# A change to a kernel

A Trainium2 kernel in raw Bass. Each change is traced through the code before it is run; then its result is given, and at the end why.

## The inputs

The reference program's inputs, by name, type and shape:

~~~text
x: float32 [8, 256, 1024]
condB_coeff: float32 [8]
itok_B_2_6: int32 [8]
mask_Bx4096x4096_ik1: int32 [8, 1024, 1024]
L0_cond_W: float32 [1024, 1024]
L0_cond_b: float32 [1024]
L1_cond_W_gate: float32 [2752, 1024]
L1_cond_W_up: float32 [2752, 1024]
L1_cond_W_down: float32 [1024, 2752]
L1_cond_A_gate: float32 [1, 16, 16, 1024]
L1_cond_B_gate: float32 [1, 16, 2752, 16]
L1_cond_A_up: float32 [1, 16, 16, 1024]
L1_cond_B_up: float32 [1, 16, 2752, 16]
L1_cond_A_down: float32 [1, 16, 16, 2752]
L1_cond_B_down: float32 [1, 16, 1024, 16]
~~~

## The kernel

This version passes the check below. Lines that stand in the diff are not repeated here, as marked.

~~~python
from contextlib import ExitStack
import numpy as np
import concourse.bass as bass
from concourse import mybir
P = 128
B, S, H, F, ADAPTERS, RANK = 8, 256, 1024, 2752, 16, 16
LORA_SCALE = 0.5
BLOCKS, PAIR = 4, 2
# ... lines 9 to 14 stand in the diff
S0 = HT * PAIR
GU_AT, DN_AT, _at = [], [], S0
for _n in SEGS:
    GU_AT.append(_at)
    DN_AT.append(_at + 2 * _n)
# ... lines 20 to 25 stand in the diff
    f32, f32r, i32 = mybir.dt.float32, mybir.dt.float32r, mybir.dt.int32
    ACT, ALU = mybir.ActivationFunctionType, mybir.AluOpType
    ds = bass.ds
    def row(t, i):
        if isinstance(i, int):
            return t[:, i, :]
# ... lines 32 to 37 stand in the diff
        def sb(name, shape, dt):
            return ctx.enter_context(nc.sbuf_tensor(name, shape, dt))
        def ps(name):
            return ctx.enter_context(nc.psum_tensor(name, [P, T], f32))
        def sem(name):
            return ctx.enter_context(nc.semaphore(name))
        def sems(name, n):
            return [sem(f"{name}{i}") for i in range(n)]
        raw = sb("raw", [P, RING, H], f32)
        raw_i = raw[:, :, :].bitcast(i32)
        hi = sb("hi", [P, RING, H], f32r)
        lo = sb("lo", [P, RING, H], f32r)
        w_in = sb("w_in", [P, 2, H], f32)
        xh = sb("xh", [P, HT, T], f32r)
        xl = sb("xl", [P, HT, T], f32r)
        x1 = sb("x1", [P, HT, T], f32)
        x1h = sb("x1h", [P, HT, T], f32r)
        x1l = sb("x1l", [P, HT, T], f32r)
        acth = sb("acth", [P, max(SEGS), T], f32r)
        actl = sb("actl", [P, max(SEGS), T], f32r)
        work = sb("work", [P, 2, T], f32)
        stage = sb("stage", [P, 2, T], f32)
        b_in = sb("b_in", [COPIES * R2, 2, max(SEGS) * P], f32)
        bd_in = sb("bd_in", [COPIES * R2, H], f32)
        b_w = sb("b_w", [COPIES * R2, RING, P], f32r)
        a_in = sb("a_in", [P, 2 * PAIR, HT, RANK], f32)
        a_w = sb("a_w", [P, HT, 4 * R2], f32r)
        ad_in = sb("ad_in", [P, PAIR, max(SEGS), RANK], f32)
        ad_w = sb("ad_w", [P, max(SEGS), 2 * R2], f32r)
        t_gate = sb("t_gate", [COPIES * R2, T], f32r)
        t_up = sb("t_up", [COPIES * R2, T], f32r)
        t_down = sb("t_down", [COPIES * R2, T], f32r)
        own_sb = sb("own_sb", [2 * R2, T], f32)
        ident_sb = sb("ident_sb", [P, P], f32)
        bias_sb = sb("bias_sb", [P, HT], f32)
        coeff_sb = sb("coeff_sb", [P, B], f32)
        coeff2 = sb("coeff2", [P, B], f32)
        ncoeff = sb("ncoeff", [P, B], f32)
        silu_warm = sb("silu_warm", [P, 1], f32)
        idx_sb = sb("idx_sb", [1, B], i32)
        gate_ps = [ps("gate_ps0"), ps("gate_ps1")]
        up_ps = [ps("up_ps0"), ps("up_ps1")]
        down_ps = [ps("down_ps0"), ps("down_ps1")]
# ... lines 81 to 88 stand in the diff
        w_loaded = sems("w_loaded", 2)
        w_ident = sems("w_ident", 2)
        raw_loaded = sems("raw_loaded", RING)
        sign_ready = sems("sign_ready", RING)
        wc_ready = sems("wc_ready", RING)
        hi_ready = sems("hi_ready", RING)
        lo_ready = sems("lo_ready", RING)
        chunk_used = sems("chunk_used", RING)
        x1h_ready = sems("x1h_ready", 2)
        x1l_ready = sem("x1l_ready")
        a_loaded = sem("a_loaded")
        ah_ready = sem("ah_ready")
        al_ready = sem("al_ready")
        ad_loaded = sem("ad_loaded")
        adh_ready = sem("adh_ready")
        adl_ready = sem("adl_ready")
        b_loaded = sem("b_loaded")
        bd_loaded = sem("bd_loaded")
        t_done = sem("t_done")
        t_low = sem("t_low")
# ... lines 109 to 114 stand in the diff
        acth_ready = sem("acth_ready")
        act_ready = sem("act_ready")
        down_read = sems("down_read", 2)
        out_stored = sems("out_stored", 2)
        block = ctx.enter_context(nc.Block())
        @block.sync
        def _(sp):
            def met():
                sp.wait_ge(idx_in, 16)
            def load_x(blk, k, acts=0):
                met()
                sp.wait_ge(xl_ready[k % 2], (HT // 2) * blk + k // 2)
                if not isinstance(acts, int):
                    sp.wait_ge(act_ready, acts)
                sp.dma_start(work[:, k % 2, :], x[ds(blk * HT + k, 1), :, :].rearrange("a p n -> p (a n)")
                             ).then_inc(x_in[k % 2], 16)
            def load_chunk(blk, at, it, u, src):
                met()
                sp.wait_ge(lo_ready[u], turn(blk, at, it))
                sp.dma_start(raw[:, u, 0:src.shape[-1]], src).then_inc(raw_loaded[u], 16)
            def load_stage0(blk, it, u):
                if u % 2 == 0:
                    o, par = 2 * it + u // 2, u // 2
                    met()
                    sp.wait_ge(wc_ready[u + 1], (HT // 2) * blk + it)
                    sp.dma_start(w_in[:, par, :], w0[ds(o, 1), :, :].rearrange("a p n -> p (a n)")
                                 ).then_inc(w_loaded[par], 16)
                c = S0 * blk + 4 * it + u
                met()
                sp.wait_ge(lo_ready[u], turn(blk, 0, it))
                sp.dma_start(raw_i[:, u, :], mask[ds(c, 1), :, :].rearrange("a p n -> p (a n)")
                             ).then_inc(raw_loaded[u], 16)
            def load_a_down(seg, adapter):
                for b in range(PAIR):
                    src = a_down[ds(adapter[b], 1), :, SEG_AT[seg] * RANK:(SEG_AT[seg] + SEGS[seg]) * RANK]
                    sp.dma_start(ad_in[:, b, 0:SEGS[seg], :].rearrange("p k r -> p (k r)"),
                                 src.rearrange("a p n -> p (a n)")).then_inc(ad_loaded, 16)
            def load_b_gu(seg, adapter):
                lo_f, n = SEG_AT[seg] * P, SEGS[seg] * P
                for q in range(COPIES):
                    for b in range(PAIR):
                        r = q * R2 + b * RANK
                        sp.dma_start(b_in[r:r + RANK, :, 0:n],
                                     b_gu[ds(adapter[b], 1), :, :, lo_f:lo_f + n].rearrange("a r g n -> (a r) g n")
                                     ).then_inc(b_loaded, 16)
            sp.dma_start(idx_sb[:, :], idx).then_inc(idx_in, 16)
# ... lines 161 to 174 stand in the diff
                           for b in range(PAIR)]
                for m, a in enumerate((a_gate, a_up)):
                    for b in range(PAIR):
                        sp.dma_start(a_in[:, PAIR * m + b, :, :].rearrange("p k r -> p (k r)"),
                                     a[ds(adapter[b], 1), :, :].rearrange("a p n -> p (a n)")).then_inc(a_loaded, 16)
                load_a_down(0, adapter)
                load_b_gu(0, adapter)
                with sp.Fori(1, S0 // RING) as it:
                    for u in range(RING):
                        load_stage0(blk, it, u)
                for q in range(COPIES):
                    for b in range(PAIR):
                        r = q * R2 + b * RANK
                        sp.dma_start(bd_in[r:r + RANK, :],
# ... lines 189 to 199 stand in the diff
                            load_chunk(blk, DN_AT[seg], it, u,
                                       wd[ds(4 * it + u, 1), :, cols].rearrange("a p n -> p (a n)"))
                    if seg + 1 < len(SEGS):
                        load_a_down(seg + 1, adapter)
                        load_b_gu(seg + 1, adapter)
                with sp.If(blk < BLOCKS - 1):
                    after = next_block(blk)
                    load_x(after, 0, acts=FT * blk + FT)
                    load_x(after, 1)
                    for u in range(RING):
                        load_stage0(after, 0, u)
                        load_x(after, 2 + u)
                    load_x(after, 6)
                    load_x(after, 7)
        @block.scalar
        def _(act):
            def copy(o, i):
                return nc.scalar.activation(o, i, ACT.Copy)
# ... lines 218 to 224 stand in the diff
                met()
                act.wait_ge(raw_loaded[u], 16 * (turn(blk, 0, it) + 1))
                nc.scalar.activation(raw[:, u, :], raw_i[:, u, :], ACT.Identity, bias=ncoeff[:, ds(b, 1)],
                                     scale=coeff2[:, ds(b, 1)]).then_inc(sign_ready[u], 1)
            def split_stage0(blk, it, u):
                act.wait_ge(wc_ready[u], (S0 // RING) * blk + it + 1)
                act.wait_ge(chunk_used[u], turn(blk, 0, it))
                copy(hi[:, u, :], raw[:, u, :]).then_inc(hi_ready[u], 1)
            def split_gu(blk, seg, it, u):
                f = 2 * it + u // 2
                met()
# ... lines 236 to 242 stand in the diff
                act.wait_ge(chunk_used[u], turn(blk, DN_AT[seg], it))
                if seg == len(SEGS) - 1:
                    h = 4 * it + u
                    copy(b_w[:, u, :], bd_in[:, ds(h * P, P)])
                act.wait_ge(raw_loaded[u], 16 * (turn(blk, DN_AT[seg], it) + 1))
                copy(hi[:, u, 0:n], raw[:, u, 0:n]).then_inc(hi_ready[u], 1)
            def finish_x1(blk, it, u):
                if u % 2 == 0:
                    return
                o, par = 2 * it + u // 2, u // 2
                met()
                act.wait_ge(chunk_used[u], turn(blk, 0, it) + 1)
                nc.scalar.activation(row(x1, o), gate_ps[par][:, :], ACT.Identity, bias=bias_sb[:, ds(o, 1)])
                nc.scalar.activation(row(x1h, o), gate_ps[par][:, :], ACT.Identity, bias=bias_sb[:, ds(o, 1)]
                                     ).then_inc(x1h_ready[par], 1)
            def form_t(blk, which, src, rows, parts):
                act.wait_ge(t_done, 2 * blk + which + 1)
                for par in range(2):
                    act.wait_ge(out_stored[par], 16 * (HT // 2) * blk)
# ... lines 262 to 277 stand in the diff
            with act.Fori(0, BLOCKS) as blk:
                def stage0_step(it, u):
                    if u == RING - 1:
                        act.wait_ge(raw_loaded[0], 16 * (turn(blk, 0, it + 2) + 1))
                    finish_x1(blk, it, u)
                    form_sign(blk, it + 1 + (u + 1) // RING, (u + 1) % RING)
                    split_stage0(blk, it + 1, u)
                with act.Fori(0, S0 // RING - 2) as it:
                    for u in range(RING):
                        stage0_step(it, u)
                it = S0 // RING - 2
                for u in range(RING - 1):
                    stage0_step(it, u)
                finish_x1(blk, it, RING - 1)
                split_stage0(blk, it + 1, RING - 1)
                act.wait_ge(a_loaded, 16 * 2 * PAIR * (blk + 1))
                copy(a_w[:, :, 0:2 * R2].rearrange("p k (m r) -> p k m r", r=RANK),
                     a_in[:, :, :, :].rearrange("p m k r -> p k m r")).then_inc(ah_ready, 1)
                for u in range(RING):
                    if u == 0:
                        act.wait_ge(b_loaded, 16 * COPIES * PAIR * (len(SEGS) * blk + 1))
                    finish_x1(blk, S0 // RING - 1, u)
                    split_gu(blk, 0, 0, u)
                form_t(blk, 0, ta_ps, 2 * R2, [(t_gate, 0), (t_up, R2)])
                for seg, n in enumerate(SEGS):
                    def finish_act(it, u, then):
# ... lines 304 to 316 stand in the diff
                    copy(ad_w[:, 0:n, 0:R2].rearrange("p k (b r) -> p k b r", r=RANK),
                         ad_in[:, :, 0:n, :].rearrange("p b k r -> p k b r")).then_inc(adh_ready, 1)
                    if seg == len(SEGS) - 1:
                        act.wait_ge(bd_loaded, 16 * COPIES * PAIR * (blk + 1))
                    for u in range(RING):
                        finish_act(2 * n // RING - 1, u, lambda: split_down(blk, seg, 0, u))
                    if seg < len(SEGS) - 1:
                        for u in range(RING):
                            split_down(blk, seg, 1, u)
                        act.wait_ge(b_loaded, 16 * COPIES * PAIR * (len(SEGS) * blk + seg + 2))
                        for u in range(RING):
                            split_gu(blk, seg + 1, 0, u)
                    else:
                        form_t(blk, 1, td_ps, R2, [(t_down, 0)])
                        def store(h):
                            par = h % 2
                            act.wait_ge(down_read[par], (3 * HT // 2) * blk + HT + h // 2 + 1)
                            act.dma_start(out[ds(HT * blk + h, 1), :, :].rearrange("a p n -> p (a n)"),
                                          stage[:, par, :]).then_inc(out_stored[par], 16)
# ... lines 336 to 348 stand in the diff
                                split_stage0(after, 0, u)
                            store(RING + u)
            for par in range(2):
                act.wait_ge(out_stored[par], 16 * (HT // 2) * BLOCKS)
        @block.vector
        def _(dve):
            def sub(o, a, b):
# ... lines 356 to 364 stand in the diff
                if u % 2 == 0:
                    dve.wait_ge(w_loaded[par], 16 * (n + 1))
                    tile = w_in[:, par, ds(o * P, P)]
                    add(tile, tile, ident_sb[:, :]).then_inc(w_ident[par], 1)
                    dve.wait_ge(w_ident[par], n + 1)
                dve.wait_ge(sign_ready[u], n + 1)
                add(raw[:, u, :], raw[:, u, :], w_in[:, par, :]).then_inc(wc_ready[u], 1)
            def split_stage0(blk, it, u):
                dve.wait_ge(hi_ready[u], turn(blk, 0, it) + 1)
                sub(lo[:, u, :], raw[:, u, :], hi[:, u, :]).then_inc(lo_ready[u], 1)
            def split_gu(blk, seg, it, u):
                f = 2 * it + u // 2
# ... lines 377 to 383 stand in the diff
                if seg == len(SEGS) - 1:
                    h = 4 * it + u
                    q = slice(R2, 2 * R2)
                    sub(b_w[q, u, :], bd_in[q, ds(h * P, P)], b_w[q, u, :])
                sub(lo[:, u, 0:n], raw[:, u, 0:n], hi[:, u, 0:n]).then_inc(lo_ready[u], 1)
            def finish_x1(blk, it, u):
                if u % 2 == 0:
                    return
                o, par = 2 * it + u // 2, u // 2
                dve.wait_ge(x1h_ready[par], (HT // 2) * blk + it + 1)
                sub(row(x1l, o), row(x1, o), row(x1h, o)).then_inc(x1l_ready, 1)
            def form_t(blk, which, src, rows, parts):
                n = 2 * blk + which + 1
                dve.wait_ge(t_low, n)
                t = stage[0:rows, 1, :]
# ... lines 399 to 420 stand in the diff
                    form_matrix(blk, it + 1 + (u + 1) // RING, (u + 1) % RING)
                    split_stage0(blk, it + 1, u)
                with dve.Fori(0, S0 // RING - 2) as it:
                    for u in range(RING):
                        stage0_step(it, u)
                it = S0 // RING - 2
                for u in range(RING - 1):
                    stage0_step(it, u)
                finish_x1(blk, it, RING - 1)
                split_stage0(blk, it + 1, RING - 1)
                dve.wait_ge(ah_ready, blk + 1)
                sub(a_w[:, :, 2 * R2:4 * R2].rearrange("p k (m r) -> p k m r", r=RANK),
                    a_in[:, :, :, :].rearrange("p m k r -> p k m r"),
                    a_w[:, :, 0:2 * R2].rearrange("p k (m r) -> p k m r", r=RANK)).then_inc(al_ready, 1)
                for u in range(RING):
                    finish_x1(blk, S0 // RING - 1, u)
                    split_gu(blk, 0, 0, u)
                form_t(blk, 0, ta_ps, 2 * R2, [(t_gate, 0), (t_up, R2)])
                for seg, n in enumerate(SEGS):
                    def finish_act(it, u, then):
                        if u % 2 == 0:
                            return then()
                        f, par = 2 * it + u // 2, u // 2
# ... lines 444 to 455 stand in the diff
                    sub(ad_w[:, 0:n, R2:2 * R2].rearrange("p k (b r) -> p k b r", r=RANK),
                        ad_in[:, :, 0:n, :].rearrange("p b k r -> p k b r"),
                        ad_w[:, 0:n, 0:R2].rearrange("p k (b r) -> p k b r", r=RANK)).then_inc(adl_ready, 1)
                    for u in range(RING):
                        finish_act(2 * n // RING - 1, u, lambda: split_down(blk, seg, 0, u))
                    def finish_down(h):
                        par = h % 2
                        dve.wait_ge(chunk_used[h % RING], turn(blk, DN_AT[seg], h // RING) + 1)
                        if seg:
                            dve.wait_ge(down_read[par], (3 * HT // 2) * blk + (HT // 2) * (seg - 1) + h // 2 + 1)
                        if seg < len(SEGS) - 1:
                            dst = x1[:, h, :]
                        else:
                            dve.wait_ge(out_stored[par], 16 * ((HT // 2) * blk + h // 2))
                            dst = stage[:, par, :]
                        add(dst, x1[:, h, :], down_ps[par][:, :]).then_inc(down_read[par], 1)
                    if seg < len(SEGS) - 1:
                        for u in range(RING):
                            finish_down(u)
                            split_down(blk, seg, 1, u)
                        for u in range(RING):
                            finish_down(RING + u)
                            split_gu(blk, seg + 1, 0, u)
                    else:
                        form_t(blk, 1, td_ps, R2, [(t_down, 0)])
                        more = blk < BLOCKS - 1
# ... lines 482 to 493 stand in the diff
                                split_stage0(blk + 1, 0, u)
        @block.tensor
        def _(pe):
            mm = nc.tensor.matmul
# ... lines 498 to 504 stand in the diff
                if last:
                    end.then_inc(chunk_used[u], 1)
            with pe.Fori(0, BLOCKS) as blk:
                with pe.Fori(0, S0 // RING) as it:
                    for par in range(2):
                        pe.wait_ge(xl_ready[par], (HT // 2) * (blk + 1))
                    for u in range(RING):
                        b, par = u % 2, u // 2
                        if b == 0:
                            pe.wait_ge(x1h_ready[par], (HT // 2) * blk + it)
                        pe.wait_ge(lo_ready[u], turn(blk, 0, it) + 1)
                        cols = slice(b * S, (b + 1) * S)
                        for k in range(HT):
                            three(gate_ps[par][:, cols], u, k, xh[:, k, cols], xl[:, k, cols], k == 0, k == HT - 1)
                pe.wait_ge(al_ready, blk + 1)
                for k in range(HT):
                    if k == 0 or k == HT - 1:
                        pe.wait_ge(x1l_ready, HT * blk + (HT if k else HT - 1))
                    mm(ta_ps[:, :], a_w[:, k, :], x1h[:, k, :], start=k == 0, stop=False)
# ... lines 524 to 547 stand in the diff
                        for u in range(RING):
                            par = u % 2
                            pe.wait_ge(down_read[par], (3 * HT // 2) * blk + (HT // 2) * seg + 2 * it + u // 2)
                            pe.wait_ge(lo_ready[u], turn(blk, DN_AT[seg], it) + 1)
# ... lines 552 to 578 stand in the diff
        "mask": mask.reshape(BLOCKS, PAIR, HT, P, HT, P).transpose(0, 4, 1, 3, 2, 5).reshape(BLOCKS * S0, P, H),
        "coeff": np.broadcast_to(np.asarray(condB_coeff), (P, B)),
# ... lines 581 to 587 stand in the diff
        "idx": np.asarray(itok_B_2_6).reshape(1, B),
        "ident": np.eye(P, dtype=np.float32),
        "own": np.where(rows[:, None] == cols[None, :], np.float32(LORA_SCALE), np.float32(0)),
    }
    arrays = {f"in_{k}": np.ascontiguousarray(v) for k, v in arrays.items()}
    nc = bacc.Bacc("TRN2", target_bir_lowering=False, num_devices=1)
    args = [nc.dram_tensor(k, v.shape, mybir.dt.from_np(v.dtype), kind="ExternalInput").ap() for k, v in arrays.items()]
    args.append(nc.dram_tensor("out", (BLOCKS * HT, P, T), mybir.dt.float32, kind="ExternalOutput").ap())
    build(nc, *args)
    got = run_bass_kernel_spmd(nc, [arrays], core_ids=[0]).results[0]["out"]
    return got.reshape(BLOCKS, H, T).transpose(0, 2, 1).reshape(B, S, H)
~~~

## The check

Each version is built for the chip and then run in the instruction-level simulator with its race detector on. The run must end, and the outputs must be finite and agree with the reference within bounds. A version can fail by a data race, a semaphore race, a deadlock, NaN or inf, wrong values, a read of memory that it has not written, or a refusal by the build. The simulator fills memory that was never written with NaN and refuses most reads of bytes that still belong to an earlier tile.

## Change 1, to the kernel above

~~~diff
--- before.py
+++ after.py
@@ -9,6 +9,8 @@
 T = PAIR * S
 HT = H // P
 FT = -(-F // P)
+HALF = F % P
+assert 2 * HALF == P
 SEGS = [8, 8, 6]
 SEG_AT = [0, 8, 16]
 RING = 4
@@ -20,6 +22,7 @@
     _at += 2 * _n + HT
 CHUNKS = _at
 TURNS = CHUNKS // RING
+X_SPLIT = [[0, 1], [2], [3], [4], [5], [6], [7], []]
 R2 = PAIR * RANK
 COPIES = 3
 def build(nc, x, mask, coeff, w0, bias, wgu, wd, a_gate, a_up, a_down, b_gu, b_down, idx, ident, own, out):
@@ -32,6 +35,11 @@
         return t[:, ds(i, 1), :].rearrange("p a n -> p (a n)")
     def next_block(blk):
         return nc.s_assert_within(blk + 1, 1, BLOCKS - 1, skip_runtime_bounds_check_because="the branch is taken before the last block only")
+    def is_half(seg, it, u):
+        return seg == len(SEGS) - 1 and isinstance(it, int) and 2 * it + u // 2 == SEGS[seg] - 1
+    def half_of(t, u):
+        c = (u % 2) * HALF
+        return t[:, u - u % 2, :].rearrange("p (k c) -> p k c", c=P)[:, :, c:c + HALF]
     def turn(blk, at, it):
         return TURNS * blk + at // RING + it
     with ExitStack() as ctx:
@@ -81,8 +89,10 @@
         ta_ps = ps("ta_ps")
         td_ps = ps("td_ps")
         consts_in = sem("consts_in")
+        own_in = sem("own_in")
         idx_in = sem("idx_in")
         coeffs_ready = sem("coeffs_ready")
+        x0_in = sems("x0_in", HT)
         x_in = sems("x_in", 2)
         xh_ready = sems("xh_ready", 2)
         xl_ready = sems("xl_ready", 2)
@@ -109,6 +119,7 @@
         t_sum = sem("t_sum")
         t_own = sem("t_own")
         t_hi = sem("t_hi")
+        t_top = sem("t_top")
         t_ready = sem("t_ready")
         silu_ready = sem("silu_ready")
         gu_read = sems("gu_read", 2)
@@ -161,14 +172,12 @@
             sp.dma_start(coeff_sb[:, :], coeff).then_inc(consts_in, 16)
             sp.dma_start(bias_sb[:, :], bias).then_inc(consts_in, 16)
             sp.dma_start(ident_sb[:, :], ident).then_inc(consts_in, 16)
-            load_x(0, 0)
-            load_x(0, 1)
             load_stage0(0, 0, 0)
-            for k in range(2, HT):
-                load_x(0, k)
+            for k in range(HT):
+                sp.dma_start(x1[:, k, :], x[k, :, :]).then_inc(x0_in[k], 16)
             for u in range(1, RING):
                 load_stage0(0, 0, u)
-            sp.dma_start(own_sb[:, :], own).then_inc(consts_in, 16)
+            sp.dma_start(own_sb[:, :], own).then_inc(own_in, 16)
             sp.wait_ge(idx_in, 16)
             with sp.Fori(0, BLOCKS) as blk:
                 adapter = [sp.value_load(idx_sb[0:1, ds(PAIR * blk + b, 1)], min_val=0, max_val=ADAPTERS - 1)
@@ -189,11 +198,17 @@
                                      b_down[ds(adapter[b], 1), :, :].rearrange("a r n -> (a r) n")
                                      ).then_inc(bd_loaded, 16)
                 for seg, n in enumerate(SEGS):
-                    with sp.Fori(0, 2 * n // RING) as it:
+                    whole = 2 * n // RING - (seg == len(SEGS) - 1)
+                    with sp.Fori(0, whole) as it:
                         for u in range(RING):
                             c = 2 * SEG_AT[seg] + 4 * it + u
                             load_chunk(blk, GU_AT[seg], it, u,
                                        wgu[ds(c, 1), :, :].rearrange("a p n -> p (a n)"))
+                    if seg == len(SEGS) - 1:
+                        for u in range(RING):
+                            c = 2 * SEG_AT[seg] + 4 * whole + u
+                            load_chunk(blk, GU_AT[seg], whole, u,
+                                       wgu[c, :, :] if u < 2 else wgu[c, :, 0:H // 2])
                     with sp.Fori(0, HT // RING) as it:
                         for u in range(RING):
                             cols = slice(SEG_AT[seg] * P, (SEG_AT[seg] + n) * P)
@@ -218,7 +233,7 @@
             def met():
                 act.wait_ge(coeffs_ready, 1)
             def split_x(blk, k):
-                act.wait_ge(x_in[k % 2], 16 * ((HT // 2) * blk + k // 2 + 1))
+                act.wait_ge(x_in[k % 2], 16 * ((HT // 2) * (blk - 1) + k // 2 + 1))
                 copy(xh[:, k, :], work[:, k % 2, :]).then_inc(xh_ready[k % 2], 1)
             def form_sign(blk, it, u):
                 b = PAIR * blk + u % 2
@@ -236,7 +251,11 @@
                 act.wait_ge(chunk_used[u], turn(blk, GU_AT[seg], it))
                 copy(b_w[:, u, :], b_in[:, u % 2, ds(f * P, P)])
                 act.wait_ge(raw_loaded[u], 16 * (turn(blk, GU_AT[seg], it) + 1))
-                copy(hi[:, u, :], raw[:, u, :]).then_inc(hi_ready[u], 1)
+                if is_half(seg, it, u):
+                    copy(half_of(hi, u), raw[:, u, 0:H // 2].rearrange("p (k c) -> p k c", c=HALF)
+                         ).then_inc(hi_ready[u], 1)
+                else:
+                    copy(hi[:, u, :], raw[:, u, :]).then_inc(hi_ready[u], 1)
             def split_down(blk, seg, it, u):
                 n = SEGS[seg] * P
                 met()
@@ -262,16 +281,13 @@
                 copy(stage[0:rows, 0, :], src[rows:2 * rows, :]).then_inc(t_low, 1)
                 act.wait_ge(t_own, 2 * blk + which + 1)
                 for dst, r in parts:
-                    copy(dst[0:R2, :], stage[r:r + R2, 1, :])
-                    last = copy(dst[R2:2 * R2, :], stage[r:r + R2, 1, :])
-                last.then_inc(t_hi, 1)
+                    copy(dst[R2:2 * R2, :], stage[r:r + R2, 1, :]).then_inc(t_hi, 1)
             act.wait_ge(coeffs_ready, 1)
             nc.scalar.activation(silu_warm[:, :], coeff_sb[:, 0:1], ACT.Silu)
-            for k in range(2):
-                split_x(0, k)
             form_sign(0, 0, 0)
-            for k in range(2, HT):
-                split_x(0, k)
+            for k in range(HT):
+                act.wait_ge(x0_in[k], 16)
+                copy(xh[:, k, :], x1[:, k, :]).then_inc(xh_ready[k % 2], 1)
             for u in range(RING):
                 form_sign(0, *divmod(u + 1, RING))
                 split_stage0(0, 0, u)
@@ -304,13 +320,25 @@
                         if u % 2 == 0:
                             return then()
                         f, par = 2 * it + u // 2, u // 2
+                        if is_half(seg, it, u):
+                            act.wait_ge(chunk_used[u - 1], turn(blk, GU_AT[seg], it) + 1)
+                            nc.scalar.activation(work[HALF:P, 0, :], gate_ps[par][0:HALF, :], ACT.Silu
+                                                 ).then_inc(silu_ready, 1)
+                            then()
+                            act.wait_ge(gu_read[par], (FT // 2) * blk + SEG_AT[seg] // 2 + it + 1)
+                            copy(acth[0:HALF, f, :], work[0:HALF, 1, :]).then_inc(acth_ready, 1)
+                            return
                         act.wait_ge(chunk_used[u], turn(blk, GU_AT[seg], it) + 1)
                         nc.scalar.activation(work[:, 0, :], gate_ps[par][:, :], ACT.Silu).then_inc(silu_ready, 1)
                         then()
                         met()
                         act.wait_ge(gu_read[par], (FT // 2) * blk + SEG_AT[seg] // 2 + it + 1)
                         copy(row(acth, f), work[:, 1, :]).then_inc(acth_ready, 1)
-                    with act.Fori(0, 2 * n // RING - 1) as it:
+                    turns = 2 * n // RING - 1 - (seg == len(SEGS) - 1)
+                    with act.Fori(0, turns) as it:
+                        for u in range(RING):
+                            finish_act(it, u, lambda: split_gu(blk, seg, it + 1, u))
+                    for it in range(turns, 2 * n // RING - 1):
                         for u in range(RING):
                             finish_act(it, u, lambda: split_gu(blk, seg, it + 1, u))
                     act.wait_ge(ad_loaded, 16 * PAIR * (len(SEGS) * blk + seg + 1))
@@ -336,13 +364,15 @@
                         more = blk < BLOCKS - 1
                         for u in range(RING):
                             with act.If(more):
-                                split_x(blk + 1, u)
+                                for k in X_SPLIT[u]:
+                                    split_x(blk + 1, k)
                             split_down(blk, seg, 1, u)
                             store(u)
                         for u in range(RING):
                             with act.If(more):
                                 after = next_block(blk)
-                                split_x(after, RING + u)
+                                for k in X_SPLIT[RING + u]:
+                                    split_x(after, k)
                                 if u == 0:
                                     form_sign(after, 0, 0)
                                 form_sign(after, *divmod(u + 1, RING))
@@ -356,9 +386,9 @@
                 return nc.vector.tensor_tensor(o, a, b, ALU.subtract)
             def add(o, a, b):
                 return nc.vector.tensor_tensor(o, a, b, ALU.add)
-            def split_x(blk, k):
+            def split_x(blk, k, src=None):
                 dve.wait_ge(xh_ready[k % 2], (HT // 2) * blk + k // 2 + 1)
-                sub(xl[:, k, :], work[:, k % 2, :], xh[:, k, :]).then_inc(xl_ready[k % 2], 1)
+                sub(xl[:, k, :], work[:, k % 2, :] if src is None else src, xh[:, k, :]).then_inc(xl_ready[k % 2], 1)
             def form_matrix(blk, it, u):
                 o, par = 2 * it + u // 2, u // 2
                 n = (HT // 2) * blk + it
@@ -377,7 +407,11 @@
                 dve.wait_ge(hi_ready[u], turn(blk, GU_AT[seg], it) + 1)
                 q = slice(R2, 2 * R2)
                 sub(b_w[q, u, :], b_in[q, u % 2, ds(f * P, P)], b_w[q, u, :])
-                sub(lo[:, u, :], raw[:, u, :], hi[:, u, :]).then_inc(lo_ready[u], 1)
+                if is_half(seg, it, u):
+                    sub(half_of(lo, u), raw[:, u, 0:H // 2].rearrange("p (k c) -> p k c", c=HALF), half_of(hi, u)
+                        ).then_inc(lo_ready[u], 1)
+                else:
+                    sub(lo[:, u, :], raw[:, u, :], hi[:, u, :]).then_inc(lo_ready[u], 1)
             def split_down(blk, seg, it, u):
                 n = SEGS[seg] * P
                 dve.wait_ge(hi_ready[u], turn(blk, DN_AT[seg], it) + 1)
@@ -399,22 +433,22 @@
                 add(t, src[0:rows, :], stage[0:rows, 0, :]).then_inc(t_sum, 1)
                 dve.wait_ge(t_sum, n)
                 nc.vector.tensor_tensor(t, t, own_sb[0:rows, :], ALU.mult).then_inc(t_own, 1)
-                dve.wait_ge(t_hi, n)
-                for dst, r in parts:
-                    last = sub(dst[2 * R2:3 * R2, :], stage[r:r + R2, 1, :], dst[r:r + R2, :])
-                last.then_inc(t_ready, 1)
+                dve.wait_ge(t_own, n)
+                for i, (dst, r) in enumerate(parts):
+                    m = 3 * blk + 2 * which + i + 1
+                    nc.vector.tensor_copy(dst[0:R2, :], stage[r:r + R2, 1, :]).then_inc(t_top, 1)
+                    dve.wait_ge(t_top, m) if r == 0 else dve.wait_ge(t_hi, m)
+                    sub(dst[2 * R2:3 * R2, :], stage[r:r + R2, 1, :], dst[r:r + R2, :]).then_inc(t_ready, 1)
             dve.wait_ge(consts_in, 16 * 3)
             nc.vector.tensor_scalar(coeff2[:, :], coeff_sb[:, :], 2.0, None, ALU.mult)
             nc.vector.tensor_scalar(ncoeff[:, :], coeff_sb[:, :], -1.0, None, ALU.mult).then_inc(coeffs_ready, 1)
-            for k in range(2):
-                split_x(0, k)
             form_matrix(0, 0, 0)
-            for k in range(2, HT):
-                split_x(0, k)
+            for k in range(HT):
+                split_x(0, k, x1[:, k, :])
             for u in range(RING):
                 form_matrix(0, *divmod(u + 1, RING))
                 split_stage0(0, 0, u)
-            dve.wait_ge(consts_in, 16 * 4)
+            dve.wait_ge(own_in, 16)
             with dve.Fori(0, BLOCKS) as blk:
                 def stage0_step(it, u):
                     finish_x1(blk, it, u)
@@ -444,12 +478,23 @@
                         done = FT * blk + SEG_AT[seg] + f + 1
                         dve.wait_ge(act_ready, done - 1)
                         dve.wait_ge(silu_ready, done)
+                        if is_half(seg, it, u):
+                            nc.vector.tensor_tensor(work[0:HALF, 1, :], work[HALF:P, 0, :], gate_ps[par][HALF:P, :],
+                                                    ALU.mult).then_inc(gu_read[par], 1)
+                            then()
+                            dve.wait_ge(acth_ready, done)
+                            sub(acth[HALF:P, f, :], work[0:HALF, 1, :], acth[0:HALF, f, :]).then_inc(act_ready, 1)
+                            return
                         nc.vector.tensor_tensor(work[:, 1, :], work[:, 0, :], up_ps[par][:, :], ALU.mult
                                                 ).then_inc(gu_read[par], 1)
                         then()
                         dve.wait_ge(acth_ready, done)
                         sub(row(actl, f), work[:, 1, :], row(acth, f)).then_inc(act_ready, 1)
-                    with dve.Fori(0, 2 * n // RING - 1) as it:
+                    turns = 2 * n // RING - 1 - (seg == len(SEGS) - 1)
+                    with dve.Fori(0, turns) as it:
+                        for u in range(RING):
+                            finish_act(it, u, lambda: split_gu(blk, seg, it + 1, u))
+                    for it in range(turns, 2 * n // RING - 1):
                         for u in range(RING):
                             finish_act(it, u, lambda: split_gu(blk, seg, it + 1, u))
                     dve.wait_ge(adh_ready, len(SEGS) * blk + seg + 1)
@@ -482,12 +527,14 @@
                         for u in range(RING):
                             finish_down(u)
                             with dve.If(more):
-                                split_x(blk + 1, u)
+                                for k in X_SPLIT[u]:
+                                    split_x(blk + 1, k)
                             split_down(blk, seg, 1, u)
                         for u in range(RING):
                             finish_down(RING + u)
                             with dve.If(more):
-                                split_x(blk + 1, RING + u)
+                                for k in X_SPLIT[RING + u]:
+                                    split_x(blk + 1, k)
                                 if u == 0:
                                     form_matrix(blk + 1, 0, 0)
                                 form_matrix(blk + 1, *divmod(u + 1, RING))
@@ -498,7 +545,8 @@
             def three(dst, u, k, vh, vl, first, last, lora=None):
                 w = slice(k * P, (k + 1) * P)
                 mm(dst, hi[:, u, w], vh, start=first, stop=False)
-                mm(dst, hi[:, u, w], vl, start=False, stop=False)
+                if vl is not None:
+                    mm(dst, hi[:, u, w], vl, start=False, stop=False)
                 if last and lora is not None:
                     mm(dst, b_w[:, u, :], lora[:, :], start=False, stop=False)
                 end = mm(dst, lo[:, u, w], vh, start=False, stop=last)
@@ -524,24 +572,50 @@
                     end = mm(ta_ps[:, :], a_w[:, k, :], x1l[:, k, :], start=False, stop=k == HT - 1)
                 end.then_inc(t_done, 1)
                 for seg, n in enumerate(SEGS):
-                    with pe.Fori(0, 2 * n // RING) as it:
-                        for u in range(RING):
-                            par = u // 2
-                            if u % 2 == 0:
-                                pe.wait_ge(gu_read[par], (FT // 2) * blk + SEG_AT[seg] // 2 + it)
-                            pe.wait_ge(lo_ready[u], turn(blk, GU_AT[seg], it) + 1)
-                            dst, t = ((gate_ps[par], t_gate), (up_ps[par], t_up))[u % 2]
-                            for k in range(HT):
-                                if k == HT - 1 and seg == 0:
-                                    pe.wait_ge(t_ready, 2 * blk + 1)
-                                three(dst[:, :], u, k, x1h[:, k, :], x1l[:, k, :], k == 0, k == HT - 1, t)
+                    def gate_or_up(it, u):
+                        par = u // 2
+                        if u % 2 == 0:
+                            pe.wait_ge(gu_read[par], (FT // 2) * blk + SEG_AT[seg] // 2 + it)
+                        pe.wait_ge(lo_ready[u], turn(blk, GU_AT[seg], it) + 1)
+                        dst, t = ((gate_ps[par], t_gate), (up_ps[par], t_up))[u % 2]
+                        for k in range(HT):
+                            if k == HT - 1 and seg == 0:
+                                pe.wait_ge(t_hi, 3 * blk + u % 2 + 1)
+                                pe.wait_ge(t_ready, 3 * blk + u % 2 + 1)
+                            three(dst[:, :], u, k, x1h[:, k, :], x1l[:, k, :], k == 0, k == HT - 1, t)
+                    def gate_and_up(it, u):
+                        par, dst = u // 2, gate_ps[u // 2][:, :]
+                        pe.wait_ge(gu_read[par], (FT // 2) * blk + SEG_AT[seg] // 2 + it)
+                        for v in (u, u + 1):
+                            pe.wait_ge(lo_ready[v], turn(blk, GU_AT[seg], it) + 1)
+                        for k in range(HT):
+                            w = slice(k * P, (k + 1) * P)
+                            mm(dst, hi[:, u, w], x1h[:, k, :], start=k == 0, stop=False)
+                            mm(dst, hi[:, u, w], x1l[:, k, :], start=False, stop=False)
+                            if k < HT - 1:
+                                mm(dst, lo[:, u, w], x1h[:, k, :], start=False, stop=False)
+                        mm(dst, b_w[:, u, :], t_gate[:, :], start=False, stop=False)
+                        mm(dst, b_w[:, u + 1, :], t_up[:, :], start=False, stop=False)
+                        for b, v in enumerate((u + 1, u)):
+                            q = slice(b * S, (b + 1) * S)
+                            mm(dst[:, q], lo[:, u, w], x1h[:, HT - 1, q], start=False, stop=b == 1
+                               ).then_inc(chunk_used[v], 1)
+                    with pe.Fori(0, 2 * n // RING - (seg == len(SEGS) - 1)) as it:
+                        for u in range(RING):
+                            gate_or_up(it, u)
+                    if seg == len(SEGS) - 1:
+                        it = 2 * n // RING - 1
+                        gate_or_up(it, 0)
+                        gate_or_up(it, 1)
+                        gate_and_up(it, 2)
                     pe.wait_ge(adl_ready, len(SEGS) * blk + seg + 1)
                     for k in range(n):
                         if k == 0 or k == n - 1:
                             pe.wait_ge(act_ready, FT * blk + SEG_AT[seg] + (n if k else n - 1))
                         start, stop = seg == 0 and k == 0, seg == len(SEGS) - 1 and k == n - 1
-                        mm(td_ps[0:2 * R2, :], ad_w[:, k, :], acth[:, k, :], start=start, stop=False)
-                        end = mm(td_ps[0:2 * R2, :], ad_w[:, k, :], actl[:, k, :], start=False, stop=stop)
+                        end = mm(td_ps[0:2 * R2, :], ad_w[:, k, :], acth[:, k, :], start=start, stop=stop)
+                        if not stop:
+                            end = mm(td_ps[0:2 * R2, :], ad_w[:, k, :], actl[:, k, :], start=False, stop=False)
                     if seg == len(SEGS) - 1:
                         end.then_inc(t_done, 1)
                     with pe.Fori(0, HT // RING) as it:
@@ -552,27 +626,34 @@
                             for k in range(n):
                                 lora = t_down if seg == len(SEGS) - 1 else None
                                 if lora is not None and k == n - 1:
-                                    pe.wait_ge(t_ready, 2 * blk + 2)
-                                three(down_ps[par][:, :], u, k, acth[:, k, :], actl[:, k, :], k == 0, k == n - 1, lora)
+                                    pe.wait_ge(t_hi, 3 * blk + 3)
+                                    pe.wait_ge(t_ready, 3 * blk + 3)
+                                three(down_ps[par][:, :], u, k, acth[:, k, :],
+                                      None if SEG_AT[seg] + k == FT - 1 else actl[:, k, :], k == 0, k == n - 1, lora)
 def kernel(x, condB_coeff, itok_B_2_6, mask_Bx4096x4096_ik1, L0_cond_W, L0_cond_b, L1_cond_W_gate, L1_cond_W_up,
            L1_cond_W_down, L1_cond_A_gate, L1_cond_B_gate, L1_cond_A_up, L1_cond_B_up, L1_cond_A_down,
            L1_cond_B_down):
     import concourse.bacc as bacc
     from concourse.bass_utils import run_bass_kernel_spmd
     FP = FT * P
-    def pad_f(a, axis):
-        widths = [(0, 0)] * a.ndim
-        widths[axis] = (0, FP - F)
-        return np.pad(a, widths)
+    def pad_f(a, axis, before=0):
+        zeros = np.zeros_like(np.take(a, range(HALF), axis))
+        full, half = np.split(a, [F - HALF], axis)
+        return np.concatenate([full, zeros, half] if before else [full, half, zeros], axis)
+    def twice(a, axis):
+        return np.concatenate([a, np.split(a, [F - HALF], axis)[1]], axis)
     def tiles(w, n_out, n_in):
         return w.reshape(n_out, P, n_in, P).transpose(0, 3, 2, 1).reshape(n_out, P, n_in * P)
     x, mask = np.asarray(x), np.asarray(mask_Bx4096x4096_ik1)
     wg, wu = (tiles(pad_f(np.asarray(w), 0), FT, HT) for w in (L1_cond_W_gate, L1_cond_W_up))
+    for w in (wg, wu):
+        w[-1, :, :H // 2] = w[-1].reshape(P, HT, P)[:, :, :HALF].reshape(P, H // 2)
     a_gate, a_up = (np.asarray(a)[0].reshape(ADAPTERS, RANK, HT, P).transpose(0, 3, 2, 1).reshape(ADAPTERS, P, -1)
                     for a in (L1_cond_A_gate, L1_cond_A_up))
-    a_down = pad_f(np.asarray(L1_cond_A_down)[0], 2)
+    a_down = twice(np.asarray(L1_cond_A_down)[0], 2)
     a_down = a_down.reshape(ADAPTERS, RANK, FT, P).transpose(0, 3, 2, 1).reshape(ADAPTERS, P, -1)
-    b_gate, b_up = (pad_f(np.asarray(b)[0].transpose(0, 2, 1), 2) for b in (L1_cond_B_gate, L1_cond_B_up))
+    b_gate, b_up = (pad_f(np.asarray(b)[0].transpose(0, 2, 1), 2, before)
+                    for b, before in ((L1_cond_B_gate, False), (L1_cond_B_up, True)))
     rows, cols = np.arange(2 * R2) % R2 // RANK, np.arange(T) // S
     arrays = {
         "x": x.reshape(BLOCKS, T, HT, P).transpose(0, 2, 3, 1).reshape(BLOCKS * HT, P, T),
@@ -581,7 +662,7 @@
         "w0": tiles(np.asarray(L0_cond_W), HT, HT),
         "bias": np.asarray(L0_cond_b).reshape(HT, P).T,
         "wgu": np.stack([wg, wu], 1).reshape(2 * FT, P, H),
-        "wd": tiles(pad_f(np.asarray(L1_cond_W_down), 1), HT, FT),
+        "wd": tiles(twice(np.asarray(L1_cond_W_down), 1), HT, FT),
         "a_gate": a_gate, "a_up": a_up, "a_down": a_down,
         "b_gu": np.stack([b_gate, b_up], 2),
         "b_down": np.asarray(L1_cond_B_down)[0].transpose(0, 2, 1),
~~~

### Trace

1. Hunks in the diff's order.
- Constants `HALF = F % P`, `X_SPLIT`; helpers `is_half`, `half_of`.
- New semaphores `own_in`, `x0_in` (8), `t_top`.
- SP: block 0 of x goes straight into `x1`; `own` counts on `own_in`; the last gate/up turn of segment 2 is peeled, with half-width loads.
- ACT: `split_x` counts from block 1; half `split_gu`; `form_t` copies only rows R2:2*R2, one `t_hi` per part; prologue from `x1`; half `finish_act`; loops peeled; `X_SPLIT`.
- DVE: the mirror of these, with `form_t` writing rows 0:R2 itself.
- PE: `three` may skip `vl`; `gate_or_up`, `gate_and_up`; adapter-down and down skip the last `actl`.
- Host: `pad_f`, `twice`, packed half weights.

2. Sizes. F = 2752 = 21*128 + 64, so HALF = 64 and the half tile is f = 21: segment 2, local index 5. `is_half` with it = 2 gives 2*2+1 = 5 for u = 2 and 3 only. Could a symbolic trip reach it? In segment 2 `turns` is 1, so the Fori covers it = 0 and splits turn 1; the Python trip it = 1 splits turn 2 as an int. Segments 0 and 1 have `turns` 3 and an empty Python range. Every half turn is an int.

3. Block 0 of x. ACT waits `x0_in[k]`, copies to `xh`; DVE waits `xh_ready`, subtracts from `x1`. Can `finish_x1` overwrite `x1` too early? PE waits `xl_ready[par]` >= 4 for both parities before its first matmul, and `finish_x1` waits `chunk_used[u]`, so all reads of that data precede the write. `x_in` first counts in block 1: k = 0 wants 16*(0+0+1), matching the first `load_x`.

4. Constants. Three DMAs now count on `consts_in`, and DVE waits 48, so no other increment can meet it. `own_sb` has its own `own_in` wait at 16 before `form_t`.

5. `form_t` counts. Per block there are three parts, so m = 3*blk + 1, 2 (which 0) and 3 (which 1). `t_hi`, `t_top` and `t_ready` each rise by three per block. For r = 0 DVE subtracts its own `dst[0:R2, :]` after `t_top`; for r = 32 it subtracts ACT's `dst[R2:2 * R2, :]` after `t_hi` >= 3*blk+2. Both inputs start in the same quadrant (0/0 or 32/32), which satisfies the two-SBUF-input rule in the Trainium skill's VectorE page.

6. Is `t_up[0:R2]` complete when PE reads it, given no `t_top` wait for that part? The later `sub` carries `t_ready`. The Trainium skill's VectorE page describes each DVE op flushing the pipe before the next starts; that page's warning concerns a following DVE op reading the result, which does not happen here. PE additionally waits `t_hi` for ACT's rows.

7. DVE no longer waits `t_hi` when which = 1. Can it overwrite `stage[:, 1, :]` under ACT's copy? The next writer is `finish_down(1)`, which waits `chunk_used[1]`; PE reaches that only past `pe.wait_ge(t_hi, 3 * blk + 3)`. Closed. For which = 0 the r = 32 part waits on both ACT copies.

8. Overwriting `t_gate` in the next block: DVE waits `t_low`, after ACT's `t_done`, after PE's earlier reads. Ordered.

9. Half loads. c = 32 + 8 + u = 40..43; the half chunks 42 and 43 fill `raw[:, u, 0:512]`. The host packs `[:, :, :64]` of [P, 8, 128] into the first 512 columns; the non-contiguous reshape copies, so the assignment does not read itself. The view with c = 64 gives 8 pieces.

10. Half splits. u = 2 writes columns 0:64 of each piece of slot 2, u = 3 writes 64:128 of slot 2. All 1024 columns of `hi[:, 2]` and `lo[:, 2]` get written. Could u = 3 write slot 2 while PE still reads its former contents? ACT has already waited `chunk_used[2]` for u = 2 in program order; DVE is behind `hi_ready[2]`. PE waits `lo_ready` for v = 2 and 3.

11. `gate_and_up`. Output rows 0:64 are gate, 64:128 are up. `b_gate` is padded after and `b_up` before, so the two LoRA matmuls add to disjoint rows. `w` keeps k = 7 after the loop, and the last low product runs over columns 0:256 then 256:512. The first raises `chunk_used[3]`, the second `chunk_used[2]`. Is slot 3 free that early? Half matmuls read only slot 2 and `b_w[:, 3]`, whose matmul was issued earlier; the TensorE page says matmuls complete in program order. `finish_act` waits `chunk_used[u - 1]`, the last one.

12. The columns 0:256 part ends without a `stop=True`. The PSUM page says `last_mm` has no observable effect, and the bits stay valid from the k = 0 start across the whole bank. Whether the builder objects is not shown.

13. Half activation. ACT writes `work[64:128, 0]`; DVE multiplies it with `gate_ps[64:128]`, one PSUM input, into `work[0:64, 1]`. ACT copies to `acth[0:64, 5]`; DVE then writes `acth[64:128, 5]` from two inputs both starting at partition 0. Waits: `silu_ready` >= 22*blk+22, `gu_read[1]` >= 11*blk+11, `acth_ready` >= 22*blk+22. The half tile adds exactly one to each. ACT's silu and DVE's read of the same bank are ordered by `silu_ready`. The next block's stage 0 writes the bank only after `act_ready`.

14. Values. `acth[:, 5]` holds hi over lo; `wd` and `a_down` repeat the last 64 features (`twice`, 2752 + 64 = 2816). So one matmul yields W*(hi+lo), and `actl` for f = 21 is rightly skipped in both places. The `td_ps` group ends on that matmul with `stop=stop` and raises `t_done`.

15. Deadlock at the half turn. At u = 2 of the last `finish_act`, `split_down` waits `chunk_used[2]`, hence all of `gate_and_up`. That needs `lo_ready[3]`, formed in turn it = 1's u = 3, and `gu_read[1]` >= 11*blk+10, from f = 19. Both lie earlier in ACT's and DVE's orders.

16. `X_SPLIT`. u = 0 takes x 0 and 1, both loaded before any stage-0 load. u = 1 takes x 2, behind `load_stage0(after, 0, 0)`, which needs `lo_ready[0]` from u = 0's `split_down`. x 3, 4 and 5 follow `lo_ready[1]`, `[2]` and `[3]` from the preceding steps; x 6 and 7 need only x 4 and 5. `store(u)` needs `finish_down(u)`, which precedes DVE's split. No cycle. The `work` slots are protected by `act_ready` at FT*blk+FT and then `xl_ready`.

17. Weighing. Every count, write order and host layout traced closes. The riskiest new access is `half_of(lo, 3)` writing slot 2, closed by `for v in (u, u + 1): pe.wait_ge(lo_ready[v], ...)` and the earlier `chunk_used[2]` wait. Residual risk is the unstopped columns in step 12 and the lines left out. The forecast is a pass.

Verdict before the run: it passes the check (chance of passing: 84 in 100).

### Result

The version passed the check.

## Why change 1 passed

A near version failed with a semaphore race:

~~~text
SemaphoreRace: SP (I-82) increments semaphore 100:consts_in from 48 to 64 and is not ordered after DVE (I-1821)'s wait for it >= 48, which can be met by SP (I-53) (incremented it to 16), SP (I-54) (incremented it to 32), SP (I-55) (incremented it to 48) and also by SP (I-54) (incremented it to 32), SP (I-55) (incremented it to 48) and this update: on hardware the wait may pass after either.
~~~

From that version to this one:

~~~diff
--- before.py
+++ after.py
@@ -90,4 +90,5 @@
         td_ps = ps("td_ps")
         consts_in = sem("consts_in")
+        own_in = sem("own_in")
         idx_in = sem("idx_in")
         coeffs_ready = sem("coeffs_ready")
@@ -177,5 +178,5 @@
             for u in range(1, RING):
                 load_stage0(0, 0, u)
-            sp.dma_start(own_sb[:, :], own).then_inc(consts_in, 16)
+            sp.dma_start(own_sb[:, :], own).then_inc(own_in, 16)
             sp.wait_ge(idx_in, 16)
             with sp.Fori(0, BLOCKS) as blk:
@@ -448,5 +449,5 @@
                 form_matrix(0, *divmod(u + 1, RING))
                 split_stage0(0, 0, u)
-            dve.wait_ge(consts_in, 16 * 4)
+            dve.wait_ge(own_in, 16)
             with dve.Fori(0, BLOCKS) as blk:
                 def stage0_step(it, u):
~~~

The easiest place to break was DVE's first wait, `dve.wait_ge(consts_in, 16 * 3)`. In the passing kernel `own` also counted on `consts_in`, but SP issued it after `load_x(0, 2)` to `load_x(0, 7)`. These wait on `xl_ready`, which DVE raises only after its wait for 48, so the fourth increment could not come early.

The change loads block 0 into `x1` without such waits. Among the stage-0 loads left before `own`, `lo_ready` and `wc_ready` are waited at 0, which holds nothing. With `own` still on `consts_in`, four DMAs of 16 are in flight, and any three make 48. The message says so: the wait can be met by I-53, I-54, I-55, or by I-54, I-55 and I-82, leaving I-53 out. DVE could then read a constant that has not landed, likely `coeff_sb`, whose load comes first.

`.then_inc(own_in, 16)` and `dve.wait_ge(own_in, 16)` leave exactly three increments for the wait at 48 and one for the other. The deciding rule comes from the message; the Trainium skill's DMA page agrees that DMAs do not complete in issue order and that a shared semaphore can be filled by a later one.

On a chip. No chip run of this version is shown, and a pass in the simulator leaves that open.

The trace in hindsight. The forecast was right. Step 4 decided the point: three DMAs on `consts_in` make 48, and `own_in` stands alone. It did not name the removed `load_x` waits that had protected the shared count.

Step 6 is false in "each DVE op flushing the pipe before the next starts": the VectorE page says that an instruction that is not held starts earlier. The `sub` is held by that page's model, since its output starts at partition 64 after a copy whose output starts at 0; the conclusion stands.

The pass settles step 12's doubt about the builder and the unstopped columns. Step 17 named another access as riskiest.

To carry over. When a change removes loads whose waits paced a DMA queue, check every semaphore that later DMAs on that queue still share: an early partial-count wait may have relied on those waits to keep the last increment back.
